# A change to a kernel

A Trainium2 kernel in Tile. Each change is traced through the code before it is run; then its result is given, and at the end why.

## The inputs

From the reference program:

~~~python
kernel_name = 'mk_seq_postln_d4_jaxref_r8_2ce64b'
~~~

The reference program's inputs, by name, type and shape:

~~~text
L0_attn_query: float32 [1, 2048, 128]
L0_attn_Wq: float32 [128, 128]
L0_attn_bq: float32 [128]
L0_attn_Wk: float32 [128, 128]
L0_attn_bk: float32 [128]
L0_attn_Wv: float32 [128, 128]
L0_attn_bv: float32 [128]
L0_attn_Wo: float32 [128, 128]
L0_attn_bo: float32 [128]
L0_ffn_router_w: float32 [8, 128]
L0_ffn_router_b: float32 [8]
L0_ffn_w1: float32 [8, 1024, 128]
L0_ffn_b1: float32 [8, 1024]
L0_ffn_w2: float32 [8, 128, 512]
L0_ffn_b2: float32 [8, 128]
L1_attn_Wq: float32 [128, 128]
L1_attn_bq: float32 [128]
L1_attn_Wk: float32 [128, 128]
L1_attn_bk: float32 [128]
L1_attn_Wv: float32 [128, 128]
L1_attn_bv: float32 [128]
L1_attn_Wo: float32 [128, 128]
L1_attn_bo: float32 [128]
L1_attn_decay_param: float32 []
L1_ffn_w1_w: float32 [512, 128]
L1_ffn_w1_s: float32 [512]
L1_ffn_w2_w: float32 [512, 128]
L1_ffn_w2_s: float32 [512]
L1_ffn_h1_w: float32 [512, 512]
L1_ffn_h1_s: float32 [512]
L1_ffn_h2_w: float32 [512, 512]
L1_ffn_h2_s: float32 [512]
L1_ffn_w3_w: float32 [128, 512]
L1_ffn_w3_s: float32 [128]
L2_attn_W_in: float32 [128, 256]
L2_attn_conv_x_w: float32 [4, 1, 128]
L2_attn_conv_x_b: float32 [128]
L2_attn_conv_z_w: float32 [4, 1, 128]
L2_attn_conv_z_b: float32 [128]
L2_attn_W_xdbl: float32 [128, 96]
L2_attn_W_dt: float32 [64, 128]
L2_attn_inv_dt: float32 [128]
L2_attn_D: float32 [128]
L2_attn_W_out: float32 [256, 128]
L2_attn_b_out: float32 [128]
L2_ffn_wqkv: float32 [2, 128, 1536]
L2_ffn_q_scale: float32 [2, 64]
L2_ffn_k_scale: float32 [2, 64]
L2_ffn_wo: float32 [2, 512, 128]
L2_ffn_ln_g: float32 [2, 128]
L2_ffn_ln_b: float32 [2, 128]
L2_ffn_w1: float32 [2, 128, 682]
L2_ffn_b1: float32 [2, 682]
L2_ffn_w2: float32 [2, 341, 128]
L2_ffn_b2: float32 [2, 128]
L3_attn_scaling: float32 [64]
L3_attn_qkv_w: float32 [1536, 128]
L3_attn_qkv_b: float32 [1536]
L3_attn_o_w: float32 [128, 1024]
L3_attn_o_b: float32 [128]
L3_ffn_w1_w: float32 [512, 128]
L3_ffn_w1_s: float32 [512]
L3_ffn_w2_w: float32 [512, 128]
L3_ffn_w2_s: float32 [512]
L3_ffn_h1_w: float32 [512, 512]
L3_ffn_h1_s: float32 [512]
L3_ffn_h2_w: float32 [512, 512]
L3_ffn_h2_s: float32 [512]
L3_ffn_w3_w: float32 [128, 512]
L3_ffn_w3_s: float32 [128]
~~~

## The kernel

This version passes the check below. Parts that the changes do not touch are left out, as marked.

~~~python
from contextlib import ExitStack
import numpy as np
import concourse.bass as bass
from concourse import mybir
from concourse._compat import with_exitstack
F32 = mybir.dt.float32
AF = mybir.ActivationFunctionType
ALU = mybir.AluOpType
AX = mybir.AxisListType
PSUM = bass.MemoryType.PSUM
MAIN = {mybir.EngineType.PE, mybir.EngineType.DVE, mybir.EngineType.Activation, mybir.EngineType.Pool}
NT = 2048
D = 128
TB = 512
NB = NT // TB
NTILE = NT // 128
HID = 341
NEG = -1e30
ALL = ("l0a", "l0f", "l1a", "l1f", "l2a", "l2f", "l3a", "l3f")
def _widths(items):
    at, n = {}, 0
    for name, w in items:
        at[name] = (n, n + w)
        n += w
    return at, n
VEC, NVEC = _widths(
    [("l0a_bo", 1), ("l1a_bq", 1), ("l1a_bk", 1), ("l1a_bo", 1)]
    + [(f"{f}_{s}", 1 if s == "w3" else 4) for f in ("l1f", "l3f") for s in ("w1", "w2", "h1", "h2", "w3")]
    + [("l2a_cxb", 1), ("l2a_czb", 1), ("l2a_inv", 1), ("l2a_D", 1), ("l2a_bo", 1)]
    + [(f"l2f{i}_{s}", w) for i in (0, 1) for s, w in (("lg", 1), ("lb", 1), ("b1a", 3), ("b1g", 3), ("b2", 1))]
    + [("l3a_sc", 1), ("l3a_bq", 8), ("l3a_bk", 4), ("l3a_bo", 1)]
)
ROW, NROW = _widths(
    [("l0a_b", 384), ("l0f_rb", 8), ("l1a_b", 256), ("l1a_p", 1), ("l2f0_qk", 256), ("l2f1_qk", 256), ("l3a_bv", 256)]
    + [("l2a_cw", 1024)]
)
CON, NCON = _widths(
    [("ident", 128), ("head", 16), ("sin", 16), ("cos", 16), ("lag", 128), ("past", 128), ("pos", 128), ("left", 1)]
    + [("band", 128), ("band0", 128), ("iota", 8)]
    + [("spread", 512), ("gather", 128), ("state", 1)]
)
FFW = 2 * 512 + 2 * 2048 + 512
# ... lines 43 to 49 stand in the diff
    def put(name, a):
        lo, hi = CON[name]
        c[: a.shape[0], lo:hi] = a.reshape(a.shape[0], -1)
    p = np.arange(128)
    put("ident", np.eye(128))
    put("head", p[:, None] // 8 == np.arange(16)[None])
    idx = np.float32(np.pi / 2) * np.arange(1, NT + 1, dtype=np.float32) / np.float32(NT)
    put("sin", np.sin(idx).reshape(NTILE, 128).T)
    put("cos", np.cos(idx).reshape(NTILE, 128).T)
    put("lag", np.maximum(p[None] - 1 - p[:, None], 0))
    put("past", p[:, None] < p[None])
    put("pos", np.broadcast_to(p[None], (128, 128)))
    put("left", 127 - p[:, None])
    j, row = np.arange(128)[None], p[:, None] % 64
    inside = (j >= row) & (j <= row + 64)
    put("band", np.where(inside, 0, NEG))
    put("band0", np.where(inside & ((j >= 64) | (p[:, None] >= 64)), 0, NEG))
    put("iota", np.broadcast_to(np.arange(8)[None], (128, 8)))
    eight = 8 * np.arange(4)[None, :, None]
    put("spread", (p % 32)[:, None, None] == eight + (p % 8)[None, None])
    put("gather", np.arange(32)[None, None] == eight + (p % 8)[:, None, None])
    put("state", -(p // 8 + 1.0))
# ... lines 72 to 74 left out
    t = np.arange(NT, dtype=f)
    freqs = t[:, None] * inv_freq[None]
    base = (half + f(0.4 * 64)) / f(1.4 * 64)
    power = (t - f(NT // 2)) / f(32)
    scale = base[None] ** power[:, None]
    cos, sin = np.cos(freqs), np.sin(freqs)
    rows = []
    for s in (scale, f(1) / scale):
        rows.append(np.concatenate([cos * s, cos * s], 1))
    for s in (scale, f(1) / scale):
        rows.append(np.concatenate([-sin * s, sin * s], 1))
    rot = np.stack(rows, 1).astype(f)
    rot = rot.reshape(NTILE, 128, 256).transpose(1, 0, 2).reshape(128, NTILE * 256)
    return c, np.ascontiguousarray(rot)
def _cols(v, n):
    v = np.asarray(v).reshape(-1)
    out = np.zeros(n * 128, v.dtype)
    out[: v.size] = v
    return out.reshape(n, 128).T
def _chunks(w):
    w = np.asarray(w)
    k = -(-w.shape[0] // 128)
    out = np.zeros((k * 128, w.shape[1]), w.dtype)
    out[: w.shape[0]] = w
    return out.reshape(k, 128, -1).transpose(1, 0, 2).reshape(128, -1)
def _lay_out(i):
    i = {k: np.asarray(v) for k, v in i.items()}
    con, rot = _tables()
    out = {"xT": i["L0_attn_query"].reshape(NT, D).T, "con": con, "rot": rot}
    cat = lambda *a: np.concatenate(a, axis=1)
    for n, a in (("l0a", "L0_attn"), ("l1a", "L1_attn")):
        out[f"w_{n}"] = cat(*(i[f"{a}_W{s}"] for s in "qkvo"))
    out["w_rt"] = i["L0_ffn_router_w"].T
    m1 = i["L0_ffn_w1"].transpose(2, 0, 1)
    m2 = i["L0_ffn_w2"].transpose(0, 2, 1).reshape(8, 4, 128, 128).transpose(2, 0, 1, 3).reshape(128, 8, 512)
    out["w_ex"] = np.concatenate([m1, m2], axis=2).reshape(128, -1)
    out["b_ex"] = np.concatenate([i["L0_ffn_b1"], i["L0_ffn_b2"]], axis=1).reshape(72, 128)
    for n, a in (("l1f", "L1_ffn"), ("l3f", "L3_ffn")):
        out[f"w_{n}"] = cat(*(_chunks(i[f"{a}_{w}_w"].T) for w in ("w1", "w2", "h1", "h2", "w3")))
    dt = np.zeros((128, 128), np.float32)
    dt[:64] = i["L2_attn_W_dt"]
    out["w_l2a"] = cat(i["L2_attn_W_in"], i["L2_attn_W_xdbl"], _chunks(i["L2_attn_W_out"]), dt)
    for n in (0, 1):
# ... lines 118 to 124 stand in the diff
        vec[:, lo:hi] = _cols(v, hi - lo)
    put("l0a_bo", i["L0_attn_bo"])
    for s in ("bq", "bk", "bo"):
        put(f"l1a_{s}", i[f"L1_attn_{s}"])
    for n, a in (("l1f", "L1_ffn"), ("l3f", "L3_ffn")):
        for s in ("w1", "w2", "h1", "h2", "w3"):
            put(f"{n}_{s}", i[f"{a}_{s}_s"])
    for s in "xz":
        put(f"l2a_c{s}b", i[f"L2_attn_conv_{s}_b"])
    put("l2a_inv", i["L2_attn_inv_dt"])
    put("l2a_D", i["L2_attn_D"])
    put("l2a_bo", i["L2_attn_b_out"])
    for n in (0, 1):
        put(f"l2f{n}_lg", i["L2_ffn_ln_g"][n])
        put(f"l2f{n}_lb", i["L2_ffn_ln_b"][n])
        put(f"l2f{n}_b1a", i["L2_ffn_b1"][n][:HID])
        put(f"l2f{n}_b1g", i["L2_ffn_b1"][n][HID:])
        put(f"l2f{n}_b2", i["L2_ffn_b2"][n])
    put("l3a_sc", np.concatenate([i["L3_attn_scaling"]] * 2))
    put("l3a_bq", i["L3_attn_qkv_b"][:1024])
    bk = i["L3_attn_qkv_b"][1024:1280].reshape(4, 64)
    put("l3a_bk", np.concatenate([bk, bk], 1))
    put("l3a_bo", i["L3_attn_o_b"])
    out["vec"] = vec
    row = np.zeros((1, NROW), np.float32)
    def put_row(name, *vs):
        lo, hi = ROW[name]
        row[0, lo:hi] = np.concatenate([np.asarray(v).reshape(-1) for v in vs])
    put_row("l0a_b", i["L0_attn_bq"], i["L0_attn_bk"], i["L0_attn_bv"])
    put_row("l0f_rb", i["L0_ffn_router_b"])
    put_row("l1a_b", i["L1_attn_bk"], i["L1_attn_bv"])
    put_row("l1a_p", i["L1_attn_decay_param"])
    for n in (0, 1):
        q, k = i["L2_ffn_q_scale"][n], i["L2_ffn_k_scale"][n]
        put_row(f"l2f{n}_qk", q, k, q[32:], q[:32], k[32:], k[:32])
    put_row("l3a_bv", i["L3_attn_qkv_b"][1280:])
    put_row("l2a_cw", np.concatenate([i[f"L2_attn_conv_{s}_w"].reshape(4, 128) for s in "xz"], 1))
# ... lines 162 to 168 stand in the diff
            self.coming += {"l0f": [], "l2f": ["w_l2f0", "w_l2f1"]}.get(s, [f"w_{s}"])
        pool = lambda n, b, **k: ctx.enter_context(tc.tile_pool(name=n, bufs=b, **k))
        self.const = pool("const", 1)
# ... lines 172 to 188 stand in the diff
        lo, hi = CON[name]
        return self.con[:, lo:hi]
    def v(self, name, k=0, rows=128):
        lo = VEC[name][0] + k
        return self.vec[:rows, lo : lo + 1]
    def r(self, name):
        lo, hi = ROW[name]
        return self.row[:, lo:hi]
# ... lines 197 to 203 stand in the diff
        self.load_ahead()
        return self.loaded.pop(name)
    def new_x(self):
        return self.tile(self.xs, [128, NT], "xT")
    def normed(self, r):
        return self.normed_rows(self.turned_rows(r))
    def turned_rows(self, r):
        tp = self.tile(self.ps_t, [128, 4, 128], "tp")
        for j in range(4):
            self.nc.tensor.transpose(tp[:, j, :], r[:, j * 128 : (j + 1) * 128], self.ident)
        return tp
    def normed_rows(self, tp):
        ln = self.moments(tp)
        self.root(ln)
        return self.scaled(tp, ln)
    def moments(self, tp):
        nc = self.nc
        st = self.tile(self.ln, [128, 4, 6], "ln_st")
        mv = self.tile(self.ln, [128, 4, 2], "ln_mv")
        for j in range(4):
            nc.vector.bn_stats(st[:, j, :], tp[:, j, :])
        for j in range(4):
            nc.vector.bn_aggr(mv[:, j, :], st[:, j, :])
        return mv, self.tile(self.ln, [128, 4], "ln_rs")
    def root(self, ln):
        nc = self.nc
        mv, rs = ln
        nc.gpsimd.tensor_scalar(rs, mv[:, :, 1], 1e-5, None, ALU.add)
        nc.gpsimd.tensor_tensor(rs, rs, self.mhalf, ALU.pow)
    def scaled(self, tp, ln):
        mv, rs = ln
        xn = self.tile(self.ln, [128, 4, 128], "ln_xn")
        for j in range(4):
            self.nc.vector.tensor_scalar(
                xn[:, j, :], tp[:, j, :], mv[:, j, 0:1], rs[:, j : j + 1], ALU.subtract, ALU.mult
            )
        return xn
    def flipped(self, xn):
        tp = self.tile(self.ps_t, [128, 4, 128], "tp")
        for j in range(4):
            self.nc.tensor.transpose(tp[:, j, :], xn[:, j, :], self.ident)
        return tp.rearrange("p a b -> p (a b)")
    def finish(self, r, b, x_new):
        self.put(self.normed(r), b, x_new)
    def put(self, xn, b, x_new):
        if x_new is None:
            self.nc.sync.dma_start(
                out=self.out[b * TB : (b + 1) * TB, :].rearrange("(a p) d -> p a d", p=128), in_=xn
            )
        else:
            self.nc.scalar.copy(x_new[:, b * TB : (b + 1) * TB], self.flipped(xn))
    def softplus(self, out, x, t1, t2):
        nc = self.nc
        nc.scalar.activation(t1, x, AF.Abs)
        nc.scalar.activation(t1, t1, AF.Exp, scale=-1.0)
        nc.scalar.activation(t2, t1, AF.Ln, bias=1.0)
        nc.vector.scalar_tensor_tensor(t2, x, 0.0, t2, ALU.max, ALU.add)
# ... lines 261 to 263 left out
    def l0a(self, xT, x_new):
        nc, tc = self.nc, self.tc
        w = self.weights("w_l0a")
        with (
            tc.tile_pool(name="l0a", bufs=2) as sb,
            tc.tile_pool(name="l0a1", bufs=1) as one,
            tc.tile_pool(name="l0a_p", bufs=2, space=PSUM) as ps,
            tc.tile_pool(name="l0a_p1", bufs=1, space=PSUM) as ps1,
        ):
            qT = self.tile(one, [128, 2, NT], "qT")
            kv = [self.tile(ps1, [128, 258], f"kv{i}") for i in (0, 1)]
            for b in range(NB):
# ... lines 276 to 285 left out
                wide = lambda x: x.unsqueeze(3).to_broadcast([128, 4, 32, 8])
# ... lines 287 to 305 left out
                tp = self.tile(self.ps_t, [128, 4, 128], "tp")
# ... lines 307 to 325 left out
                tp = self.tile(self.ps_t, [128, 4, 128], "tp")
# ... lines 327 to 362 left out
    def load_experts(self, pool):
        nc, g = self.nc, self.g
        BF = mybir.dt.bfloat16
# ... lines 366 to 375 left out
        self.dram = self.ctx.enter_context(self.tc.tile_pool(name="dram", bufs=1, space=bass.MemoryType.DRAM))
        rows = self.dram.tile([3, 72, 128], BF, tag="b_rows", name="b_rows")
# ... lines 378 to 388 left out
    def l0f(self, xT, x_new):
# ... lines 390 to 392 left out
        with (
            tc.tile_pool(name="l0f", bufs=2) as sb,
            tc.tile_pool(name="l0f1", bufs=1) as one,
            tc.tile_pool(name="l0f_h", bufs=2, space=PSUM) as psh,
            tc.tile_pool(name="l0f_a", bufs=2, space=PSUM) as psa,
        ):
# ... lines 399 to 403 left out
            pos = self.c("pos")
# ... lines 405 to 431 left out
                tp = self.tile(self.ps_t, [128, 4, 128], "tp")
# ... lines 433 to 440 left out
            wide = lambda x: x.unsqueeze(2).to_broadcast([128, NTILE, 8])
# ... lines 442 to 445 left out
            for i in (0, 1):
                m = small([128, NTILE], f"top{i}")
                nc.vector.tensor_reduce(m, lg, AX.X, ALU.max)
                at = small([128, NTILE, 8], "at")
# ... lines 450 to 462 left out
            both = self.tile(one, [128, NTILE, 8], "both")
# ... lines 464 to 523 left out
            slot, row = parts
# ... lines 525 to 545 left out
            xg_of, xt_of, h_of, a_of, e_of = {}, {}, {}, {}, {}
# ... lines 547 to 552 left out
            def turn(n):
                tp = self.tile(self.ps_t, [128, 4, 128], "tp")
                nc.tensor.transpose(tp[:, 0, :], xg_of.pop(n), self.ident)
                xt = self.tile(sb, [128, 128], "xt")
                nc.scalar.copy(xt, tp[:, 0, :])
                xt_of[n] = xt
# ... lines 559 to 584 left out
            def result(n):
# ... lines 586 to 589 left out
                at = self.tile(sb, [128, 4, 128], "aT")
                nc.vector.tensor_copy(at, tp)
                y = self.tile(self.ps_t, [128, 4, 128], "tp")
# ... lines 593 to 637 left out
    def l1a(self, xT, x_new):
        nc, tc = self.nc, self.tc
        w = self.weights("w_l1a")
        with (
            tc.tile_pool(name="l1a", bufs=2) as sb,
            tc.tile_pool(name="l1a1", bufs=1) as one,
            tc.tile_pool(name="l1a_p", bufs=3, space=PSUM) as ps,
            tc.tile_pool(name="l1a_p1", bufs=1, space=PSUM) as ps1,
        ):
# ... lines 647 to 666 left out
            for b in range(NB):
# ... lines 668 to 670 left out
                qT = self.tile(sb, [128, 4, 128], "qT")
# ... lines 672 to 678 left out
                kT = self.tile(sb, [128, 512], "kT")
# ... lines 680 to 698 left out
                for j in range(4):
# ... lines 700 to 710 left out
                    new = self.tile(sb, [128, 128], "mem")
# ... lines 712 to 716 left out
                oT = self.tile(sb, [128, 512], "oT")
# ... lines 718 to 723 left out
    def ternary(self, name, xT, x_new):
# ... lines 725 to 729 left out
        with (
            tc.tile_pool(name=name, bufs=2) as sb,
            tc.tile_pool(name=f"{name}_p", bufs=6, space=PSUM) as ps,
# ... lines 733 to 766 left out
    def l2a(self, xT, x_new):
# ... lines 768 to 773 left out
        with (
            tc.tile_pool(name="l2a", bufs=2) as sb,
            tc.tile_pool(name="l2a1", bufs=1) as one,
            tc.tile_pool(name="l2a_p", bufs=1, space=PSUM) as ps,
        ):
# ... lines 779 to 781 left out
            wb = self.tile(one, [128, 2, 16, 8], "wb")
# ... lines 783 to 789 left out
            def conv(b, i, got):
                p = self.tile(self.ps_t, [128, 512], "tp")
                for k in (1, 0, 2, 3):
                    lo = max(0, 1 - k) if b == 0 else 0
                    hi = min(512, 513 - k) if b == NB - 1 else 512
                    at = b * TB + k - 1
# ... lines 796 to 816 left out
                p = self.tile(self.ps_t, [128, 512], "tp")
# ... lines 818 to 822 left out
                p = self.tile(self.ps_t, [128, 512], "tp")
# ... lines 824 to 842 left out
                    p = self.tile(self.ps_t, [128, 512], "tp")
# ... lines 844 to 866 left out
                p = self.tile(self.ps_t, [128, 512], "tp")
# ... lines 868 to 893 left out
            pairs = [(a, j) for j in range(4) for a in (0, 2)]
# ... lines 895 to 966 left out
    def l2f(self, x0T, x_new):
        nc, tc = self.nc, self.tc
        BF = mybir.dt.bfloat16
        w0 = self.weights("w_l2f0")
        ws = [w0, self.loaded.pop("w_l2f1")]
        T = 2 * NTILE
        with (
            tc.tile_pool(name="l2f", bufs=2) as sb,
            tc.tile_pool(name="l2f1", bufs=1) as one,
            tc.tile_pool(name="l2f_p2", bufs=3, space=PSUM) as ps2,
        ):
# ... lines 978 to 993 left out
            h_of, qk_of, sq_of, rn_of, v_of, vo_of, q_of, k_of = {}, {}, {}, {}, {}, {}, {}, {}
            e_of, et_of, o_of, x1_of, h2_of, xn_of, hn_of, f_of, r_of = {}, {}, {}, {}, {}, {}, {}, {}, {}
            rot_of, late = {}, []
# ... lines 997 to 1012 left out
            def normed_late(n, b, r):
                tp = self.turned_rows(r)
                ln = self.moments(tp)
                self.root(ln)
                def scaled():
                    xn_of[n, b] = self.scaled(tp, ln)
                late.append(scaled)
            def project(t):
# ... lines 1021 to 1042 left out
                wide = lambda a: a.unsqueeze(2).to_broadcast([128, 2, 8, a.shape[2]])
# ... lines 1044 to 1051 left out
                p = self.tile(self.ps_t, [128, 512], "tp")
# ... lines 1053 to 1079 left out
            def turn(t):
                tp = self.tile(ps2, [128, 8, 128], "p2")
                qkf = qk_of.pop(t)
                for c in range(8):
                    nc.tensor.transpose(tp[:, c, :], qkf[:, c * 128 : (c + 1) * 128], self.ident)
                qT = self.tile(sb, [128, 4, 128], "qT")
                kT = self.tile(sb, [128, 4, 192], "kT", bufs=3)
                nc.scalar.copy(qT, tp[:, 0:4])
                nc.scalar.copy(kT[:, :, 64:192], tp[:, 4:8])
                if t % NTILE == 0:
                    nc.gpsimd.memset(kT[:, :, 0:64], 0.0)
                else:
                    nc.gpsimd.tensor_copy(kT[:, :, 0:64], k_of[t - 1][:, :, 128:192])
                q_of[t], k_of[t] = qT, kT
            def probs(t):
                s = self.tile(ps2, [128, 2, 4, 128], "p2")
                qT, kT = q_of.pop(t), k_of[t]
# ... lines 1097 to 1122 left out
            def exponentials(t):
                nc.scalar.activation(e_of[t], e_of[t], AF.Exp)
            def quotients(t):
                e = e_of[t]
                den = self.tile(sb, [128, 2, 4], "den")
# ... lines 1128 to 1130 left out
            def turn_probs(t):
# ... lines 1132 to 1136 left out
                et = self.tile(sb, [128, 2, 4, 128], "et")
                nc.scalar.copy(et, tp)
                et_of[t] = et
            def mixed(t):
                n, i = divmod(t, NTILE)
                b, j = divmod(i, 4)
                if j == 0:
                    o_of[n, b] = self.tile(sb, [128, 4, TB], "oT")
                et, vs = et_of.pop(t), (vo_of.pop(t), v_of[t])
                po = self.tile(self.ps_t, [128, 4, 128], "tp")
                for c in range(4):
                    for half in (0, 1):
                        m = slice(64 * half, 64 * half + 64)
                        for r in (0, 1):
                            h = 2 * c + r
                            nc.tensor.matmul(
                                po[64 * r : 64 * r + 64, c, m],
                                lhsT=vs[half][:, h * 64 : (h + 1) * 64],
                                rhs=et[:, r, c, m],
                                start=True,
                                stop=True,
                            )
                nc.scalar.copy(o_of[n, b][:, :, j * 128 : (j + 1) * 128], po)
            def ff1(n, b):
                w, cols = ws[n], slice(b * TB, (b + 1) * TB)
                wo = w[:, 1536:2048].rearrange("p (k m) -> p k m", k=4)
                oT = o_of.pop((n, b))
                y = self.tile(self.ps_t, [128, 512], "tp")
# ... lines 1165 to 1189 left out
            def ff4(n, b, cs):
                w1 = ws[n][:, 2048 : 2048 + 2 * HID]
                hn = hn_of[n, b]
                if 0 in cs:
                    f_of[n, b] = self.tile(sb, [128, 3, 512], "f", bufs=1)
                f = f_of[n, b]
                for c in cs:
                    m = min(128, HID - c * 128)
                    p = self.tile(ps2, [128, 1024], "p2")
                    for i in (0, 1):
                        at = i * HID + c * 128
# ... lines 1201 to 1213 left out
            def ff5(n, b):
                w2 = ws[n][:, 2048 + 2 * HID : L2FW].rearrange("p (k m) -> p k m", k=3)
                cols = slice(b * TB, (b + 1) * TB)
                f, x1 = f_of.pop((n, b)), x1_of[n, b]
                y = self.tile(self.ps_t, [128, 512], "tp")
# ... lines 1219 to 1221 left out
                if n == 0:
                    nc.vector.scalar_tensor_tensor(x2[:, cols], y, self.v("l2f0_b2"), x1, ALU.add, ALU.add)
                    if b == NB - 1:
                        self.load_ahead()
                else:
                    r = self.tile(sb, [128, TB], "r", bufs=1)
                    nc.vector.scalar_tensor_tensor(r, y, self.v("l2f1_b2"), x1, ALU.add, ALU.add)
                    nc.gpsimd.tensor_add(r, r, x0T[:, cols])
                    r_of[n, b] = r
            def ff6(n, b):
                if n == 1:
                    normed_late(n, b, r_of.pop((n, b)))
            def ff7(n, b):
                if n == 1:
                    self.put(xn_of.pop((n, b)), b, x_new)
            pieces = (ff1, ff2, ff3, ff4a, None, ff4c, ff5, ff6, ff7)
            def forward(tick):
                for k, piece in reversed(list(enumerate(pieces))):
                    vb, rest = divmod(tick - 8 - k, 4)
                    if piece and rest == 0 and 0 <= vb < T // 4:
                        piece(*divmod(vb, NB))
            rotation(0)
            shifted(0, 0)
            with self.tc.manual_schedule(engines=MAIN - {mybir.EngineType.Pool}):
                for tick in range(T + 13):
                    due = lambda lag: 0 <= tick - lag < T
# ... lines 1248 to 1251 left out
                    if due(5):
                        mixed(tick - 5)
                    forward(tick)
                    if due(4):
                        turn_probs(tick - 4)
                    if due(2):
                        turn(tick - 2)
                    if due(3):
                        exponentials(tick - 3)
                    if due(0):
                        norms(tick)
                    if due(3):
                        quotients(tick - 3)
                    while late:
                        late.pop(0)()
                    if due(0):
                        normalized(tick)
# ... lines 1269 to 1281 stand in the diff
            small = self.tile(one, [128, 2], "small")
            self.softplus(scale, self.v("l3a_sc"), small[:, 0:1], small[:, 1:2])
# ... lines 1284 to 1387 stand in the diff
                f = rec_of[k]
                nc.scalar.activation(f, f, AF.Exp)
# ... lines 1390 to 1462 stand in the diff
        nc.sync.dma_start(out=x[:, b * TB : (b + 1) * TB], in_=g["xT"][:, b * TB : (b + 1) * TB])
    net.load_ahead()
    experts = ExitStack()
    if "l0f" in stages:
        net.load_experts(experts.enter_context(tc.tile_pool(name="experts", bufs=1)))
    steps = {
        "l0a": net.l0a,
        "l0f": net.l0f,
        "l1a": net.l1a,
        "l1f": lambda a, b: net.ternary("l1f", a, b),
        "l2a": net.l2a,
        "l2f": net.l2f,
        "l3a": net.l3a,
        "l3f": lambda a, b: net.ternary("l3f", a, b),
    }
    banks = None
    for s in stages:
        x_new = None if s == stages[-1] else net.new_x()
        n = 1 if s == "l3a" else 2
        if n != banks:
            if banks:
                shared.close()
            shared = ExitStack()
            net.ps_t = shared.enter_context(tc.tile_pool(name=f"ps_t{len(net.coming)}", bufs=n, space=PSUM))
            banks = n
# ... lines 1488 to 1493 stand in the diff
    import concourse.bacc as bacc
    import concourse.tile as tile
    nc = bacc.Bacc("TRN2", target_bir_lowering=False, num_devices=1)
    g = {
        k: nc.dram_tensor(f"in_{k}_dram", a.shape, mybir.dt.from_np(a.dtype), kind="ExternalInput").ap()
        for k, a in arrays.items()
    }
    out = nc.dram_tensor("out_0_dram", (NT, D), F32, kind="ExternalOutput").ap()
    with tile.TileContext(nc) as tc:
        _program(tc, g, out, stages)
    return nc
def kernel(**inputs):
    from concourse.bass_utils import run_bass_kernel_spmd as run
    arrays = _lay_out(inputs)
    nc = _build(arrays)
    r = run(nc, [{f"in_{k}_dram": a for k, a in arrays.items()}], core_ids=[0])
    return r.results[0]["out_0_dram"].reshape(1, NT, D)
~~~

## The check

Each version is built for the chip and then run in the instruction-level simulator with its race detector on. The run must end, and the outputs must be finite and agree with the reference within bounds. A version can fail by a data race, a semaphore race, a deadlock, NaN or inf, wrong values, a read of memory that it has not written, or a refusal by the build. The simulator fills memory that was never written with NaN and refuses most reads of bytes that still belong to an earlier tile. Tile gives a tile its slot at its first write; tiles of one tag take their slots in the order in which the code first writes them, while other ready work may be reordered; a deadlock over slots is found when the kernel is built. The race detector takes semaphore waits and drains, with what follows from them, as order. Queue order serves between TensorE's matmuls and transposes, except in the row-tile case below; on another engine it does not order a compute instruction's write after an earlier compute instruction's read, whatever the distance. It also counts as data races, when nothing orders them, two engines on one PSUM bank and 32-partition quadrant, reads included; two matmuls from different row tiles of one tiling mode into one bank and quadrant; and two Pool instructions in which different Q7 cores both read or both write the same 16 partitions, the cores being counted from each operand's start partition. A wait on an engine's compute instruction covers its earlier compute instructions. Most reads of SBUF or PSUM bytes last written under another tensor's name are refused, padding included.

## Change 1, to the kernel above

~~~diff
--- before.py
+++ after.py
@@ -43,7 +43,11 @@
 L2FW = 1536 + 512 + 2 * HID + 384
 WIDTHS = {
     "w_l0a": 512, "w_l1a": 512, "w_l1f": FFW, "w_l2a": 736,
-    "w_l2f0": L2FW, "w_l2f1": L2FW, "w_l3a": 2560, "w_l3f": FFW,
+    "w_l2f0": L2FW, "w_l2f1": L2FW, "w_l3a": 3072, "w_l3f": FFW,
+}
+SLOTS = {
+    "w_l0a": "wb", "w_l1a": "ws", "w_l1f": "wb", "w_l2a": "ws", "w_l2f0": "wb", "w_l2f1": "ws", "w_l3a": "ws",
+    "w_l3f": "wb",
 }
 def _tables():
     c = np.zeros((128, NCON), np.float32)
@@ -118,7 +122,9 @@
         out[f"w_l2f{n}"] = cat(
             i["L2_ffn_wqkv"][n], _chunks(i["L2_ffn_wo"][n]), i["L2_ffn_w1"][n], _chunks(i["L2_ffn_w2"][n])
         )
-    out["w_l3a"] = cat(i["L3_attn_qkv_w"].T, _chunks(i["L3_attn_o_w"].T))
+    wo = np.asarray(i["L3_attn_o_w"]).T.reshape(16, 64, 128)
+    heads = [4 * g + h for g in range(4) for h in (0, 2)] + [4 * g + h for g in range(4) for h in (1, 1, 3, 3)]
+    out["w_l3a"] = cat(i["L3_attn_qkv_w"].T, _chunks(wo[heads].reshape(-1, 128)))
     vec = np.zeros((128, NVEC), np.float32)
     def put(name, v):
         lo, hi = VEC[name]
@@ -162,7 +168,7 @@
     out["row"] = row
     return {k: np.ascontiguousarray(v) for k, v in out.items()}
 class _Net:
-    def __init__(self, ctx, tc, g, out, stages):
+    def __init__(self, ctx, tc, g, out, stages, rows_ctx):
         self.ctx, self.tc, self.nc, self.g, self.out = ctx, tc, tc.nc, g, out
         self.loaded, self.coming = {}, []
         for s in stages:
@@ -172,17 +178,21 @@
         self.wts = pool("wts", 1)
         self.xs = pool("xs", 2)
         self.ln = pool("ln", 2)
+        rows = rows_ctx.enter_context(tc.tile_pool(name="rows", bufs=1))
         self.ps_t = None
         nc = self.nc
-        self.con = self.tile(self.const, [128, NCON], "con")
+        self.con = self.tile(rows, [128, NCON], "con")
         nc.scalar.dma_start(out=self.con, in_=g["con"])
         self.vec = self.tile(self.const, [128, NVEC], "vec")
         nc.scalar.dma_start(out=self.vec, in_=g["vec"])
-        self.row = self.tile(self.const, [128, NROW], "row")
+        self.row = self.tile(rows, [128, NROW], "row")
         nc.scalar.dma_start(out=self.row, in_=g["row"].to_broadcast([128, NROW]))
+        self.bv = self.tile(self.const, [128, 256], "bv")
+        nc.gpsimd.tensor_copy(self.bv, self.r("l3a_bv"))
         self.mhalf = self.tile(self.const, [128, 4], "mhalf")
         nc.vector.memset(self.mhalf, -0.5)
-        self.ident = self.c("ident")
+        self.ident = self.tile(self.const, [128, 128], "ident")
+        nc.gpsimd.tensor_copy(self.ident, self.c("ident"))
     def tile(self, pool, shape, tag, bufs=None):
         return pool.tile(shape, F32, tag=tag, name=tag, bufs=bufs)
     def c(self, name):
@@ -197,7 +207,7 @@
     def load_ahead(self):
         if self.coming:
             name = self.coming.pop(0)
-            w = self.tile(self.wts, [128, WIDTHS[name]], f"w{len(self.coming) % 2}")
+            w = self.tile(self.wts, [128, WIDTHS[name]], SLOTS[name])
             self.nc.sync.dma_start(out=w, in_=self.g[name])
             self.loaded[name] = w
     def weights(self, name):
@@ -1269,13 +1279,13 @@
     def l3a(self, xT, x_new):
         nc, tc = self.nc, self.tc
         w = self.weights("w_l3a")
-        wo = w[:, 1536:2560].rearrange("p (k m) -> p k m", k=8)
+        wo = w[:, 1536:3072].rearrange("p (k m) -> p k m", k=12)
         rows = (slice(0, 64), slice(64, 128))
         with (
             tc.tile_pool(name="l3a", bufs=2) as sb,
             tc.tile_pool(name="l3a1", bufs=1) as one,
-            tc.tile_pool(name="l3a_s", bufs=2, space=PSUM) as ps,
-            tc.tile_pool(name="l3a_t", bufs=1, space=PSUM) as pst,
+            tc.tile_pool(name="l3a_d", bufs=2, space=bass.MemoryType.DRAM) as dram,
+            tc.tile_pool(name="l3a_s", bufs=3, space=PSUM) as ps,
             tc.tile_pool(name="l3a_o", bufs=1, space=PSUM) as pso,
         ):
             scale = self.tile(one, [128, 1], "scale")
@@ -1284,104 +1294,112 @@
             nc.vector.tensor_scalar(scale, scale, float(np.float32(1.442695041) / np.float32(8.0)), None, ALU.mult)
             bqs = self.tile(one, [128, 8], "bqs")
             nc.vector.tensor_scalar(bqs, self.vec[:, VEC["l3a_bq"][0] : VEC["l3a_bq"][1]], scale, None, ALU.mult)
-            kT = self.tile(one, [128, 4, NT // 2], "kT")
+            kT = self.tile(one, [128, 4, NT], "kT")
             v = self.tile(one, [128, NTILE, 256], "v")
-            for b in (0, 1):
+            chunks = kT.rearrange("p g (j m k) -> p g j m k", m=NB, k=32)
+            for b in range(NB):
                 for g in range(4):
                     p = self.tile(ps, [128, 2, 512], "s")[:, 0, :]
-                    for h, r in enumerate(rows):
-                        at = (b + 2 * h) * TB
+                    for r in rows:
                         nc.tensor.matmul(
                             p[r, :],
                             lhsT=w[:, 1024 + g * 64 : 1088 + g * 64],
-                            rhs=xT[:, at : at + TB],
+                            rhs=xT[:, b * TB : (b + 1) * TB],
                             start=True,
                             stop=True,
                         )
-                    nc.scalar.activation(
-                        kT[:, g, b * TB : (b + 1) * TB], p, AF.Identity, bias=self.v("l3a_bk", g)
-                    )
-            for t in range(NTILE):
+                    to = chunks[:, g, :, b, :]
+                    at = p.rearrange("p (j k) -> p j k", k=32)
+                    if g % 2:
+                        nc.vector.tensor_scalar(to, at, self.v("l3a_bk", g), None, ALU.add)
+                    else:
+                        nc.scalar.activation(to, at, AF.Identity, bias=self.v("l3a_bk", g))
+            oA = self.tile(one, [128, 4, 512], "oA")
+            oB = self.tile(one, [128, 8, 512], "oB")
+            xp = oA.rearrange("p c t -> p (c t)")
+            for b in range(NB):
+                nc.gpsimd.tensor_copy(
+                    xp.rearrange("p (j m k) -> p j m k", m=NB, k=32)[:, :, b, :],
+                    xT[:, b * TB : (b + 1) * TB].rearrange("p (j k) -> p j k", k=32),
+                )
+            for j in range(NTILE):
                 p = self.tile(ps, [128, 2, 512], "s")[:, 0, :]
                 nc.tensor.matmul(
-                    p[:, 0:256], lhsT=xT[:, t * 128 : (t + 1) * 128], rhs=w[:, 1280:1536], start=True, stop=True
+                    p[:, 0:256], lhsT=xp[:, 128 * j : 128 * j + 128], rhs=w[:, 1280:1536], start=True, stop=True
                 )
-                nc.vector.tensor_add(v[:, t, :], p[:, 0:256], self.r("l3a_bv"))
-            groups = [(b, g, t) for b in range(NB) for g in range(4) for t in range(4)]
-            n = 4 * len(groups)
-            q_of, nm_of, den_of, e_of, et_of, po_of, pos_of, rec_of, on_of, oT_of = ({} for _ in range(10))
-            def queries(b, c):
-                p = self.tile(self.ps_t, [128, 512], "tp")
+                nc.vector.tensor_add(v[:, j, :], p[:, 0:256], self.bv)
+            groups = [(b, t, g) for b in range(NB) for t in range(4) for g in range(4)]
+            n = 2 * len(groups)
+            q_of, nm_of, den_of, e_of, et_of, po_of, pos_of, rec_of, ot_of, oT_of = ({} for _ in range(10))
+            st_of, f_of, eb_of, etb_of, pob_of, r_of = ({} for _ in range(6))
+            def queries(s):
+                b, t, g = groups[s // 2]
+                c = 2 * g + s % 2
+                at = b * TB + t * 128
+                p = self.tile(self.ps_t, [128, 512], "tp")[:, 0:128]
                 nc.tensor.matmul(
-                    p, lhsT=w[:, c * 128 : (c + 1) * 128], rhs=xT[:, b * TB : (b + 1) * TB], start=True, stop=True
+                    p, lhsT=w[:, c * 128 : (c + 1) * 128], rhs=xT[:, at : at + 128], start=True, stop=True
                 )
-                q = self.tile(sb, [128, 512], "qT", bufs=4)
-                nc.scalar.activation(q, p, AF.Identity, bias=bqs[:, c : c + 1], scale=scale)
-                qx = self.tile(sb, [128, 512], "qx", bufs=4)
+                q = self.tile(sb, [128, 128], "qT", bufs=5)
+                nc.vector.tensor_scalar(q, p, scale, bqs[:, c : c + 1], ALU.mult, ALU.add)
+                qx = self.tile(sb, [128, 128], "qx", bufs=5)
                 nc.sync.dma_start(out=qx[64:128, :], in_=q[0:64, :])
                 nc.sync.dma_start(out=qx[0:64, :], in_=q[64:128, :])
-                q_of[b, 2 * c] = (q, qx)
-                q_of[b, 2 * c + 1] = (qx, q)
-            def scores(u, c):
-                k, h = divmod(u, 4)
-                b, g, t = groups[k]
+                q_of[s] = (q, qx)
+            def scores_a(s, c):
+                k, h = divmod(s, 2)
+                g = groups[k][2]
                 if h == 0 and c == 0:
-                    nm_of[k] = self.tile(sb, [128, 4, 2], "nm", bufs=3)
-                    den_of[k] = self.tile(sb, [128, 4, 2], "den", bufs=3)
+                    nm_of[k] = self.tile(sb, [128, 2, 2], "nm", bufs=3)
+                    den_of[k] = self.tile(sb, [128, 2, 2], "den", bufs=3)
                 p = self.tile(ps, [128, 2, 512], "s")
                 for i, r in enumerate(rows):
+                    at = (2 * c + i) * 512
                     nc.tensor.matmul(
-                        p[:, i, :],
-                        lhsT=q_of[b, 4 * g + h][i][r, t * 128 : (t + 1) * 128],
-                        rhs=kT[r, g, c * 512 : (c + 1) * 512],
-                        start=True,
-                        stop=True,
+                        p[:, i, :], lhsT=q_of[s][i][r, :], rhs=kT[r, g, at : at + 512], start=True, stop=True
                     )
                 p = p.rearrange("p h k -> p (h k)")
                 nc.vector.tensor_reduce(nm_of[k][:, h, c : c + 1], p, AX.X, ALU.max, negate=True)
-                return p
-            def exponentials(u, c, p):
-                k, h = divmod(u, 4)
-                e = self.tile(sb, [128, 1024], f"e{c}")
+                e_of[s, c] = p
+            def exponentials_a(s, c):
+                k, h = divmod(s, 2)
+                e = self.tile(sb, [128, 1024], "e", bufs=3)
                 nc.scalar.activation(
-                    e, p, AF.Exp, bias=nm_of[k][:, h, c : c + 1], accum_out=den_of[k][:, h, c : c + 1]
+                    e, e_of[s, c], AF.Exp, bias=nm_of[k][:, h, c : c + 1], accum_out=den_of[k][:, h, c : c + 1]
                 )
-                e_of[u, c] = e
-            def turn(u, c):
-                e = e_of.pop((u, c))
-                tp = [self.tile(pst, [128, 8, 64], f"t{i}") for i in (0, 1)]
+                e_of[s, c] = e
+            def turn_a(s, c):
+                e = e_of.pop((s, c))
+                tp = self.tile(ps, [128, 2, 512], "s").rearrange("p i (j q) -> p i j q", j=8)
                 for j in range(8):
                     for i, r in enumerate(rows):
-                        nc.tensor.transpose(tp[i][:, j, :], e[r, j * 128 : (j + 1) * 128], self.ident[r, r])
-                et = self.tile(sb, [128, 2, 8, 64], f"et{c}")
-                nc.vector.tensor_copy(et[:, 0], tp[0])
-                nc.scalar.copy(et[:, 1], tp[1])
-                et_of[u, c] = et
-            def mixed(u):
-                k, h = divmod(u, 4)
-                g = groups[k][1]
-                if h == 0:
-                    po_of[k] = self.tile(pso, [128, 4, 128], "po")
-                ets = [et_of.pop((u, c)) for c in (0, 1)]
+                        nc.tensor.transpose(tp[:, i, j, :], e[r, j * 128 : (j + 1) * 128], self.ident[r, r])
+                et = self.tile(sb, [128, 2, 8, 64], f"et{c}", bufs=2 - c)
+                nc.scalar.copy(et, tp)
+                et_of[s, c] = et
+            def mixed_a(s):
+                k, h = divmod(s, 2)
+                g = groups[k][2]
+                po = self.tile(pso, [128, 128], "po")
+                ets = [et_of.pop((s, c)) for c in (0, 1)]
                 for j in range(8):
                     for c, r in enumerate(rows):
-                        t = j // 4 * 8 + c * 4 + j % 4
                         nc.tensor.matmul(
-                            po_of[k][r, h, :].rearrange("p (i q) -> p i q", i=2),
-                            lhsT=v[:, t, g * 64 : (g + 1) * 64],
+                            po[r, :].rearrange("p (i q) -> p i q", i=2),
+                            lhsT=v[:, 8 * c + j, g * 64 : (g + 1) * 64],
                             rhs=ets[c][:, :, j, :],
                             start=j == 0,
                             stop=j == 7,
                         )
-                if h == 3:
-                    pos_of[k] = self.tile(sb, [128, 4, 128], "pos")
-                    nc.scalar.copy(pos_of[k], po_of.pop(k))
-            wide = lambda x: x.unsqueeze(2).to_broadcast([128, 4, 2])
+                if h == 0:
+                    pos_of[k] = self.tile(sb, [128, 2, 128], "pos")
+                nc.scalar.copy(pos_of[k][:, h, :], po)
+            wide = lambda x: x.unsqueeze(2).to_broadcast([128, 2, 2])
             def factors1(k):
                 nm = nm_of.pop(k)
-                m = self.tile(sb, [128, 4], "m4")
+                m = self.tile(sb, [128, 2], "m2")
                 nc.vector.tensor_reduce(m, nm, AX.X, ALU.min)
-                f = self.tile(sb, [128, 4, 2], "f8")
+                f = self.tile(sb, [128, 2, 2], "f4")
                 nc.gpsimd.tensor_sub(f, wide(m), nm)
                 rec_of[k] = f
             def factors2(k):
@@ -1390,73 +1408,199 @@
                 nc.gpsimd.tensor_mul(den_of[k], den_of[k], f)
             def factors3(k):
                 f = rec_of[k]
-                m = self.tile(sb, [128, 4], "s4")
+                m = self.tile(sb, [128, 2], "s2")
                 nc.vector.tensor_reduce(m, den_of.pop(k), AX.X, ALU.add)
                 nc.vector.reciprocal(m, m)
                 nc.gpsimd.tensor_mul(f, f, wide(m))
             def divided(k):
-                tp = self.tile(self.ps_t, [128, 4, 128], "tp")
+                tp = self.tile(self.ps_t, [128, 4, 128], "tp")[:, 0:2]
                 pos = pos_of.pop(k)
-                for h in range(4):
+                for h in range(2):
                     nc.tensor.transpose(tp[:, h, :], pos[:, h, :], self.ident)
-                ot = self.tile(sb, [128, 4, 2, 64], "ot")
+                ot_of[k] = tp
+            def divided2(k):
+                ot = self.tile(sb, [128, 2, 2, 64], "ot")
                 nc.vector.tensor_mul(
                     ot.rearrange("p h c d -> p (h c) d"),
-                    tp.rearrange("p h (c d) -> p (h c) d", c=2),
-                    rec_of.pop(k).rearrange("p h c -> p (h c)").unsqueeze(2).to_broadcast([128, 8, 64]),
+                    ot_of[k].rearrange("p h (c d) -> p (h c) d", c=2),
+                    rec_of.pop(k).rearrange("p h c -> p (h c)").unsqueeze(2).to_broadcast([128, 4, 64]),
                 )
-                on = self.tile(sb, [128, 4, 64], "on")
+                on = self.tile(sb, [128, 2, 64], "on")
                 nc.gpsimd.tensor_add(on, ot[:, :, 0, :], ot[:, :, 1, :])
-                on_of[k] = on
+                ot_of[k] = on
             def turned(k):
-                b, g, t = groups[k]
-                if g == 0 and t == 0:
-                    oT_of[b] = self.tile(one, [128, 8, 512], "oT", bufs=2)
-                tp = self.tile(self.ps_t, [128, 4, 128], "tp")
-                on = on_of.pop(k).rearrange("p h d -> p (h d)")
+                b, t, g = groups[k]
+                tp = self.tile(self.ps_t, [128, 4, 128], "tp")[:, 0]
+                nc.tensor.transpose(tp, ot_of.pop(k).rearrange("p h d -> p (h d)"), self.ident)
+                nc.vector.tensor_copy(oA[:, g, t * 128 : (t + 1) * 128], tp)
+            def scores_b(s, x):
+                g = groups[s // 2][2]
+                if x == 0:
+                    st_of[s] = self.tile(sb, [128, 5, 8], "st", bufs=3)
+                p = self.tile(ps, [128, 2, 512], "s")
+                for m in range(NB):
+                    for i, r in enumerate(rows):
+                        at = (2 * x + i) * 32
+                        nc.tensor.matmul(
+                            p[32 * m : 32 * m + 32, i, :],
+                            lhsT=q_of[s][1 - i][r, at : at + 32],
+                            rhs=chunks[r, g, :, m, :],
+                            start=True,
+                            stop=True,
+                        )
+                nc.vector.tensor_reduce(st_of[s][:, 4, 2 * x : 2 * x + 2], p, AX.X, ALU.max, negate=True)
+                eb_of[s, x] = p
+            def exponentials_b(s, x):
+                e = self.tile(sb, [128, 2, 512], f"eb{x}", bufs=3)
+                st = st_of[s]
                 for i in (0, 1):
-                    nc.tensor.transpose(tp[:, i, :], on[:, i * 128 : (i + 1) * 128], self.ident)
-                nc.scalar.copy(oT_of[b][:, 2 * g : 2 * g + 2, t * 128 : (t + 1) * 128], tp[:, 0:2])
-            def out(b):
+                    at = 2 * x + i
+                    nc.scalar.activation(
+                        e[:, i, :],
+                        eb_of[s, x][:, i, :],
+                        AF.Exp,
+                        bias=st[:, 4, at : at + 1],
+                        accum_out=st[:, 4, 4 + at : 5 + at],
+                    )
+                eb_of[s, x] = e
+                if x:
+                    q_of.pop(s)
+                    d = dram.tile([NB, 32, 8], F32, tag="std", name="std")
+                    nc.sync.dma_start(out=d.rearrange("m q f -> (m q) f"), in_=st[:, 4, :])
+                    for a in range(4):
+                        nc.sync.dma_start(out=st[32 * a : 32 * a + 32, 0:4, :], in_=d.rearrange("m q f -> q m f"))
+            def joined1(s):
+                st = st_of[s]
+                mn = self.tile(sb, [128, 4], "mn")
+                nc.vector.tensor_reduce(mn, st[:, 0:4, 0:4].rearrange("p m f -> p f m"), AX.X, ALU.min)
+                d = self.tile(sb, [128, 5, 4], "dm")
+                nc.gpsimd.tensor_sub(d, st[:, :, 0:4], mn.unsqueeze(1).to_broadcast([128, 5, 4]))
+                f_of[s] = d
+            def joined2(s):
+                d = f_of[s]
+                nc.scalar.activation(d, d, AF.Exp, scale=-1.0)
+                dn = self.tile(sb, [128, 4, 4], "dn")
+                nc.gpsimd.tensor_mul(dn, d[:, 0:4, :], st_of.pop(s)[:, 0:4, 4:8])
+                st_of[s] = dn
+            def joined3(s):
+                d = f_of.pop(s)
+                den = self.tile(sb, [128, 4], "db")
+                nc.vector.tensor_reduce(den, st_of.pop(s).rearrange("p m f -> p f m"), AX.X, ALU.add)
+                nc.vector.reciprocal(den, den)
+                f = self.tile(sb, [128, 4], "fb")
+                nc.gpsimd.tensor_mul(f, d[:, 4, :], den)
+                for x in (0, 1):
+                    e = eb_of[s, x]
+                    nc.gpsimd.tensor_mul(
+                        e, e, f[:, 2 * x : 2 * x + 2].unsqueeze(2).to_broadcast([128, 2, 512])
+                    )
+            def turn_b(s, x):
+                if x == 0:
+                    etb_of[s] = self.tile(sb, [128, 4, 512], "etb")
+                nc.vector.transpose(
+                    etb_of[s][:, 2 * x : 2 * x + 2, :].rearrange("p i k -> p (i k)"),
+                    eb_of.pop((s, x)).rearrange("p i k -> p (i k)"),
+                )
+            def mixed_b(s):
+                b, t, g = groups[s // 2]
+                po = self.tile(pso, [128, 128], "po")
+                et = etb_of.pop(s)
+                for j in range(NTILE):
+                    r = rows[j % 2]
+                    nc.tensor.matmul(
+                        po[r, :].rearrange("p (i q) -> p i q", i=4),
+                        lhsT=v[:, j, g * 64 : (g + 1) * 64],
+                        rhs=et[:, :, 32 * j : 32 * j + 32],
+                        start=j < 2,
+                        stop=j >= NTILE - 2,
+                    )
+                nc.vector.tensor_copy(oB[:, 2 * g + s % 2, t * 128 : (t + 1) * 128], po)
+            def out1(b):
                 y = self.tile(self.ps_t, [128, 512], "tp")
-                oT = oT_of.pop(b)
-                for c in range(8):
-                    nc.tensor.matmul(y, lhsT=wo[:, c, :], rhs=oT[:, c, :], start=c == 0, stop=c == 7)
+                for c in range(12):
+                    nc.tensor.matmul(
+                        y, lhsT=wo[:, c, :], rhs=oA[:, c, :] if c < 4 else oB[:, c - 4, :], start=c == 0, stop=c == 11
+                    )
                 r = self.tile(sb, [128, TB], "r", bufs=1)
                 nc.vector.scalar_tensor_tensor(
                     r, y, self.v("l3a_bo"), xT[:, b * TB : (b + 1) * TB], ALU.add, ALU.add
                 )
-                self.finish(r, b, x_new)
-            pairs = [(b, c) for b in range(NB) for c in range(8)]
-            for c in (0, 1):
-                queries(*pairs[c])
-            for c in (0, 1):
-                exponentials(0, c, scores(0, c))
-            steps = ((factors1, 3), (factors2, 4), (factors3, 5), (divided, 6), (turned, 7))
-            for u in range(n + 6):
-                if u < n:
-                    turn(u, 0)
-                if u + 1 < n:
-                    both = [scores(u + 1, c) for c in (0, 1)]
-                    exponentials(u + 1, 0, both[0])
-                if u < n:
-                    turn(u, 1)
-                if u + 1 < n:
-                    exponentials(u + 1, 1, both[1])
-                if 0 < u <= n:
-                    mixed(u - 1)
-                for step, late in steps:
-                    k, h = divmod(u - late, 4)
-                    if h == 0 and 0 <= k < len(groups):
-                        step(k)
-                k, h = divmod(u - 9, 16)
-                if h == 12 and k % 4 == 3 and k > 0:
-                    out(groups[k * 4 + 3][0])
-                if u % 8 == 4 and u // 8 + 2 < len(pairs):
-                    queries(*pairs[u // 8 + 2])
+                r_of[b] = r
+            def out2(b):
+                r_of[b] = self.turned_rows(r_of[b])
+            def out3(b):
+                tp = r_of[b]
+                ln = self.moments(tp)
+                self.root(ln)
+                r_of[b] = tp, ln
+            def out4(b):
+                r_of[b] = self.scaled(*r_of[b])
+            def out5(b):
+                self.put(r_of.pop(b), b, x_new)
+            have = lambda s: 0 <= s < n
+            def late(f, s, by, odd):
+                k, h = divmod(s - by, 2)
+                if h == odd and 0 <= k < len(groups):
+                    f(k)
+            def ends(f, s, by):
+                if (s - by) % 32 == 31 and have(s - by):
+                    f((s - by) // 32)
+            def step(s):
+                new = have(s + 1)
+                if new:
+                    scores_a(s + 1, 0)
+                if have(s):
+                    turn_a(s, 0)
+                if have(s - 1):
+                    joined3(s - 1)
+                late(factors1, s, 0, 1)
+                if new:
+                    exponentials_a(s + 1, 0)
+                    scores_b(s + 1, 0)
+                ends(out1, s, 3)
+                if new:
+                    exponentials_b(s + 1, 0)
+                if have(s - 2):
+                    turn_b(s - 2, 1)
+                late(divided2, s, 3, 0)
+                if have(s - 1):
+                    mixed_a(s - 1)
+                ends(out2, s, 4)
+                if new:
+                    scores_a(s + 1, 1)
+                ends(out3, s, 4)
+                if have(s):
+                    turn_a(s, 1)
+                late(factors2, s, 0, 1)
+                if new:
+                    exponentials_a(s + 1, 1)
+                    scores_b(s + 1, 1)
+                late(factors3, s, 1, 1)
+                if have(s):
+                    joined1(s)
+                if have(s - 1):
+                    turn_b(s - 1, 0)
+                ends(out4, s, 4)
+                if new:
+                    exponentials_b(s + 1, 1)
+                if have(s):
+                    joined2(s)
+                if have(s - 2):
+                    mixed_b(s - 2)
+                late(turned, s, 3, 0)
+                ends(out5, s, 4)
+                if have(s + 3):
+                    queries(s + 3)
+                late(divided, s, 2, 0)
+            with tc.manual_schedule(engines=MAIN - {mybir.EngineType.Pool}):
+                for s in (0, 1):
+                    queries(s)
+                for s in range(-1, n + 5):
+                    step(s)
 @with_exitstack
 def _program(ctx: ExitStack, tc, g, out, stages=ALL):
-    net = _Net(ctx, tc, g, out, stages)
+    rows_ctx = ExitStack()
+    net = _Net(ctx, tc, g, out, stages, rows_ctx)
     nc = net.nc
     x = net.new_x()
     for b in range(NB):
@@ -1488,6 +1632,8 @@
         steps[s](x, x_new)
         if s == "l0f":
             experts.close()
+        if s == "l2f" or s == stages[-1]:
+            rows_ctx.close()
         x = x_new
     shared.close()
 def _build(arrays, stages=ALL):
~~~

### Trace

1. The diff, in order.
 - `WIDTHS`/`SLOTS`: `w_l3a` 2560→3072. Weight tags become `wb`/`ws`, with `w_l3a` in `ws` and `w_l3f` in `wb`.
 - `_lay_out`: the output weight is regathered into 24 head blocks.
 - `_Net`: `con` and `row` move to a pool `rows`; new const tiles `bv` and `ident`.
 - `l3a` pools: DRAM pool `l3a_d`; PSUM tag `s` goes to 3 slots of two banks; `pst` is gone; `po` is one bank.
 - `kT` becomes `[128,4,2048]`, permuted; `xp` is built in `oA`.
 - Steps of `l3a`: path A (query-major) and path B (key chunks on quadrants, statistics through DRAM, VectorE transpose), under a manual schedule.
 - `_program`: `rows_ctx.close()` after `l2f`.

2. Weights. `wb` is sized by FFW = 1024+4096+512 = 5632 columns, `ws` by L2FW = 2048+682+384 = 3114 (3072 fits). Loads run l0a wb, l1a ws, l1f wb, l2a ws, l2f0 wb, l2f1 ws, l3a ws, l3f wb. The `load_ahead` in `ff5` at n=0 loads `w_l3a` into `ws` while `w_l2f1` is still to be used for n=1. Is that a slot deadlock? The DMA waits for the release of `w_l2f1`. SP is not among the engines of the manual schedule, and the remaining printed l2f work needs nothing from `w_l3a`. With other ready work free to go ahead, the load is only late. `w_l3f` needs `wb`, whose `w_l2f0` is finished by then.

3. Regathered heads. A: `4g+h`, h in (0,2), gives 8 blocks, so chunk g holds heads 4g and 4g+2. B: (1,1,3,3) gives chunk 4+2g = head 4g+1 twice and 4+2g+1 = head 4g+3 twice. That is 24·64 = 1536 rows, 12 chunks, 1536+1536 = 3072 columns. This agrees with `k=12`.

4. Lifetime of `con`/`row`. `bv` and `ident` are copied by Pool from loaded tiles into const. After `l2f`, the printed l3a reads `self.bv`, `self.ident`, `self.v`, all const. `ternary` for l3f is mostly left out, so a read of `con` there cannot be excluded from the printed lines. The constants named for l3f are all in `VEC`. `rows` opened after `ln` and before `experts`, which is closed earlier, so it is the last SBUF pool still open. The second `close()` does nothing.

5. SBUF during l3a, bytes per partition, entries padded to 32.
 - const: vec 320, bv 1024, mhalf 32, ident 512 = 1888.
 - wts: 22528+12480 = 35008. xs: 16384. ln: 2·(96+32+32+2048) = 4416.
 - one: kT 32768, v 16384, oA 8192, oB 16384, three small 96 = 73824.
 - sb: qT and qx 5120; nm and den 192; e 12288; et0 8192; et1 4096; pos 2048; m2, f4, s2 192; ot 2048; on 1024; st 480; eb0 and eb1 24576; mn, dm, dn, db, fb 512; etb 16384; r 2048 = 79200.
 - Sum 210720. The Trainium skill's SBUF page leaves about 208 KiB, 212992, after the descriptor scratch. It fits by about 2,100, and only because `rows` is closed.

6. PSUM: `s` 3·2 = 6 banks, `po` 1, `tp` 1 (n=1 for l3a). Exactly 8.

7. Key order. Token b·512+32j+k goes to position 128j+32b+k in `chunks[:, g, :, b, :]`. `xp` uses the same map, so `v[:, j]` row 32m+k is position 128j+32m+k. Path A: chunk c covers positions 1024c..., bank i the 512 at (2c+i)·512; `turn_a` gives key tile 8c+j; `v[:, 8*c+j]` matches.

8. Path B. `queries` makes heads 2c and 2c+1. `q_of[s][i][r]` gives head 2c for both i; `[1-i]` gives 2c+1. Partition 32m+q holds query q against chunk m, free index 32j+k. VectorE transposes 32×32 blocks, so `etb[32m+k, i, 32j+q]` meets `v[:, j]` row 32m+k. `mixed_b` puts even j in the lower half and odd j in the upper; the doubled head rows add them.

9. Row tiles. In `scores_a`, `scores_b` and `turn_a`, i selects both row half and bank, so no two row tiles share a bank at once. `mixed_a`/`mixed_b` use K=128 and different quadrants; `start=j < 2` opens each half once. In `scores_b`, K=64 with a 32-column output starts at 0/32/64/96, which are legal positions. The output there is `[32,512]` against a moving `[64,16,32]`; 16·32 = 512, so counts agree. Whether the builder wants equal ranks is not printed.

10. Tag `s`, one step: scores_a(s+1,0), turn_a(s,0), scores_b(s+1,0), scores_a(s+1,1), turn_a(s,1), scores_b(s+1,1). The fourth needs one slot released: the copy of `turn_a(s, 0)` and `exponentials_a(s+1, 0)` are written before it. The fifth needs turn_a's own copy. The sixth needs `exponentials_b(s+1, 0)`, earlier too. The next step's first needs the copy of `turn_a(s, 1)`, earlier too. No cycle.

11. Tag `tp`, one slot. `divided` ends even steps; `divided2` reads it in the following odd step before any other `tp`. `out1` is at s%32 = 2, even, consumed at once. At s=35: divided2, out2, out3, out4, turned, out5, queries, in that order, each read before the next first write. At s=-1, `ends` gives 28 and 27, not 31; `late` gives k<0. Last: out1(3) at s=130, out5 at 131; the loop reaches 132.

12. Other slots. `et1` has one: mixed_a(s-1) precedes turn_a(s,1). `etb` has two: turn_b(s+2,0) comes at s+3, after mixed_b(s) at s+2. `eb1` has three: exponentials_b(s+1,1) follows turn_b(s-2,1) in the same step. qT has five, with about three live. `po`: mixed_a's copy is written before mixed_b.

13. Is `oA`/`oB` overwritten too early? For b=0, mixed_b(31) and turned(15) are at s=33, out1 at 34; mixed_b(32) is later in step 34, turned(16) at 35. All 64 pieces are present and none replaced.

14. Statistics. `st[:, 4, :]` has all 8 columns written before the DMA of x=1; four DMAs fill rows 0:4 on all 128 partitions before `joined1`. d = nm - min(nm) ≥ 0, exp(-d) ≤ 1; dn sums over m; f = d[4]/den. That is a correct softmax join, with no unwritten read. The DRAM write-then-read needs the completion semaphore, which Tile generates.

15. Engines: Pool touches only SBUF (`ot`, `e`, `d`, `xp`, copies), each operand starting at partition 0. `divided2` has one PSUM input. The two pointer scalars in `queries` share fp32.

16. No fault is established. The riskiest new access is the shared `tp`/`s` slot chain, closed by the step order in 10 and 11. Remaining doubts are the margin of about 2,100 bytes and builder rules for the 3-D moving operand and the wide VectorE transpose. The forecast is that it passes.

Verdict before the run: it passes the check (chance of passing: 80 in 100).

### Result

The version passed the check.

## Why change 1 passed

A near version was refused by the build:

~~~text
ValueError: I-8654 (InstTensorScalarPtr): ins[0], tensor 'tp_8651', is in PSUM, which the Pool engine (nc.gpsimd) cannot read or write, and the compiler refuses it. Issue this instruction on nc.vector or nc.scalar, or give it a tensor in SBUF
  line 1648, in _build: _program(tc, g, out, stages)
  line 1631, in _program: steps[s](x, x_new)
  line 1596, in l3a: queries(s)
  line 1343, in queries: nc.gpsimd.tensor_scalar(q, p, scale, bqs[:, c : c + 1], ALU.mult, ALU.add)
~~~

From that version to this one (the hunks that bear on the fault; 3 others are left out):

~~~diff
--- before.py
+++ after.py
@@ -1341,5 +1342,5 @@
                 )
                 q = self.tile(sb, [128, 128], "qT", bufs=5)
-                nc.gpsimd.tensor_scalar(q, p, scale, bqs[:, c : c + 1], ALU.mult, ALU.add)
+                nc.vector.tensor_scalar(q, p, scale, bqs[:, c : c + 1], ALU.mult, ALU.add)
                 qx = self.tile(sb, [128, 128], "qx", bufs=5)
                 nc.sync.dma_start(out=qx[64:128, :], in_=q[0:64, :])
@@ -1380,5 +1381,5 @@
                 k, h = divmod(s, 2)
                 g = groups[k][2]
-                po = self.tile(pso, [128, 128], "poa")
+                po = self.tile(pso, [128, 128], "po")
                 ets = [et_of.pop((s, c)) for c in (0, 1)]
                 for j in range(8):
@@ -1393,5 +1394,5 @@
                 if h == 0:
                     pos_of[k] = self.tile(sb, [128, 2, 128], "pos")
-                nc.gpsimd.tensor_copy(pos_of[k][:, h, :], po)
+                nc.scalar.copy(pos_of[k][:, h, :], po)
             wide = lambda x: x.unsqueeze(2).to_broadcast([128, 2, 2])
             def factors1(k):
@@ -1432,5 +1433,5 @@
                 tp = self.tile(self.ps_t, [128, 4, 128], "tp")[:, 0]
                 nc.tensor.transpose(tp, ot_of.pop(k).rearrange("p h d -> p (h d)"), self.ident)
-                nc.gpsimd.tensor_copy(oA[:, g, t * 128 : (t + 1) * 128], tp)
+                nc.vector.tensor_copy(oA[:, g, t * 128 : (t + 1) * 128], tp)
             def scores_b(s, x):
                 g = groups[s // 2][2]
@@ -1503,5 +1504,5 @@
             def mixed_b(s):
                 b, t, g = groups[s // 2]
-                po = self.tile(pso, [128, 128], "pob")
+                po = self.tile(pso, [128, 128], "po")
                 et = etb_of.pop(s)
                 for j in range(NTILE):
@@ -1514,5 +1515,5 @@
                         stop=j >= NTILE - 2,
                     )
-                nc.gpsimd.tensor_copy(oB[:, 2 * g + s % 2, t * 128 : (t + 1) * 128], po)
+                nc.vector.tensor_copy(oB[:, 2 * g + s % 2, t * 128 : (t + 1) * 128], po)
             def out1(b):
                 y = self.tile(self.ps_t, [128, 512], "tp")
@@ -1587,9 +1588,9 @@
                 if have(s - 2):
                     mixed_b(s - 2)
-                late(divided, s, 2, 0)
                 late(turned, s, 3, 0)
                 ends(out5, s, 4)
                 if have(s + 3):
                     queries(s + 3)
+                late(divided, s, 2, 0)
             with tc.manual_schedule(engines=MAIN - {mybir.EngineType.Pool}):
                 for s in (0, 1):
~~~

It passes because the one-slot `tp` chain and the engine choices both hold. `divided` is the last writer of `tp` in an even step, after `queries(s + 3)`. `divided2`, which reads it, is the first `tp` user of the next step.

The near version stopped earlier, at build. The message names `nc.gpsimd.tensor_scalar(q, p, scale, ...)` reading `tp_8651` in PSUM. The rule is in the message and in the Trainium skill's PSUM page: Pool has no PSUM access. This version issues that line on `nc.vector`. The near version also had Pool reading `po` or `tp` in three `tensor_copy` lines; here they are `nc.scalar.copy(pos_of[k][:, h, :], po)` and two `nc.vector.tensor_copy`.

By the code, not run, at least two more near-version faults lay behind. Tags `poa` and `pob` with `s` and `tp` need, at this version's pool sizes, 1+1+6+1 = 9 banks of 8; one tag `po` makes 8. And `late(divided, s, 2, 0)` stood before `queries(s + 3)`. From s=2, the queries matmul would wait for a `tp` that `divided2` frees only in the next step, while VectorE, in manual order, has the `tensor_reduce` of that next step's first `scores_a` ahead of `divided2`, and the matmuls it reads stand behind the queries matmul on TensorE: a cycle.

On a chip. No chip run of this version is shown, and a pass in the simulator leaves that open.

The trace in hindsight. The forecast was right. Steps 6, 11 and 15 decided it: 8 banks, the `tp` order, and Pool kept to SBUF.

Step 12 is false in "about three live": in written order a step holds s+1 and s+2, then s+2 and s+3, so two of five slots. Step 13 is false in "All 64 pieces are present": one b needs 4·4 = 16 in `oA` and 8·4 = 32 in `oB`, 48 in all; the order it gives is right.

The sums of step 5 recount to 210720, about 2,100 under the limit. The pass settles its space doubt and, for the checker, the 3-D moving operand and the VectorE transpose. Step 4 rested on left-out lines of `ternary`.

To carry over. When work is moved between engines and PSUM tags are cut to one slot, check that no Pool operand is in PSUM, that the banks sum to at most 8, and that each tile's last read is written before the tag's next first write.
